# A change to a kernel

A Trainium2 kernel in raw Bass. Each change is traced through the code before it is run; then its result is given, and at the end why.

## The inputs

From the reference program:

~~~python
kernel_name = 'mk_cond_resid_d1_seqx_r2_6301cc'
_drawn_inputs = setup_inputs
def setup_inputs(seed: int=0):
    np.random.seed(seed)
    _w = jnp.asarray
    def _rec_inputs():
        import jax
        import jax.numpy as jnp
        _rk = jax.random.key(seed)
        x = -0.0002928 + 1 * jax.random.normal(jax.random.fold_in(_rk, 1), (8, 512, 512), jnp.float32)
        _lenS = 512 - jax.random.randint(jax.random.fold_in(_rk, 7), (8,), 0, max(1, 512 // 4) + 1, jnp.int32)
        _lenS2 = 512 - jax.random.randint(jax.random.fold_in(_rk, 8), (8,), 0, max(1, 512 // 4) + 1, jnp.int32)
        cond_1024 = 0.0061147 + 1.02565 * jax.random.normal(jax.random.fold_in(_rk, 11), (8, 512), jnp.float32)
        return (x, cond_1024)
    x, cond_1024 = _rec_inputs()
    def _L0_cond_setup():
        import jax, jax.numpy as jnp
        import numpy as np
        D_MODEL = 512
        NUM_HEADS = 16
        HEAD_DIM = D_MODEL // NUM_HEADS
        def _split_heads(t):
            B, S, _ = t.shape
            return t.reshape(B, S, NUM_HEADS, HEAD_DIM).transpose(0, 2, 1, 3)
        key = jax.random.key(seed)
        ks = jax.random.split(key, 8)
        B, S = (4, 512)
        scale = 1.0 / np.sqrt(D_MODEL)
        return {'x': jax.random.normal(ks[0], (B, S, D_MODEL), jnp.float32), 'tokens': jax.random.normal(ks[1], (B, 1, D_MODEL), jnp.float32), 'Wq': jax.random.normal(ks[2], (D_MODEL, D_MODEL), jnp.float32) * scale, 'bq': jnp.zeros((D_MODEL,), jnp.float32), 'Wk': jax.random.normal(ks[3], (D_MODEL, D_MODEL), jnp.float32) * scale, 'bk': jnp.zeros((D_MODEL,), jnp.float32), 'Wv': jax.random.normal(ks[4], (D_MODEL, D_MODEL), jnp.float32) * scale, 'bv': jnp.zeros((D_MODEL,), jnp.float32)}
    _L0_cond_all = _L0_cond_setup()
    _L0_cond_in = {k: v for k, v in _L0_cond_all.items() if k in ('Wq', 'bq', 'Wk', 'bk', 'Wv', 'bv')}
    del _L0_cond_all
    return {'x': x, 'cond_1024': cond_1024, 'L0_cond_Wq': _L0_cond_in['Wq'], 'L0_cond_bq': _L0_cond_in['bq'], 'L0_cond_Wk': _L0_cond_in['Wk'], 'L0_cond_bk': _L0_cond_in['bk'], 'L0_cond_Wv': _L0_cond_in['Wv'], 'L0_cond_bv': _L0_cond_in['bv']}
def setup_inputs(seed=0):
    import zlib
    import numpy as np
    out = dict(_drawn_inputs(seed))
    spreads = {'L0_cond_bq': (0.0, 0.38), 'L0_cond_bk': (0.0, 0.8), 'L0_cond_bv': (0.0, 0.1)}
    factors = {}
    for name, (base, spread) in spreads.items():
        noise = np.random.default_rng([zlib.crc32(name.encode()), seed]).standard_normal(out[name].shape)
        drawn = base * np.exp(spread * noise) if base else spread * noise
        out[name] = jnp.asarray(drawn.astype(out[name].dtype))
    for name, factor in factors.items():
        out[name] = (out[name] * factor).astype(out[name].dtype)
    return out
~~~

## The kernel

This version passes the check below. Parts that the changes do not touch are left out, as marked.

~~~python
from contextlib import ExitStack
import concourse.bass as bass
from concourse import mybir
F32 = mybir.dt.float32
F32R = mybir.dt.float32r
ALU = mybir.AluOpType
ACT = mybir.ActivationFunctionType
AXX = mybir.AxisListType.X
P = 128
B, S, D = 8, 512, 512
H, HD = 16, 32
KC = D // P
G = B * KC
NSLOT = 3
NB = 2
SLOTS = 16
SCALE = float(HD) ** -0.5
FIN = 4
HALF = S // 2
WARM, V_AHEAD, Q_LO_BEHIND, OPENING = 4, 8, 22, 25
FIRST_ORDER = ((0, 0, 6), (1, 0, 3), (0, 6, 12), (1, 3, 12))
FIRST_MAXIMA = (0, 1, 1, 1, 2, 1, 1, 1, 1, 1, 1, 1, 1, 1, 1, 1)
MAX_LEAD = 9
FIRST_PROJ = (1, 2, 3, 3, 3, 3, 3, 2, 2, 2, 2, 2, 2, 2, 2, 2)
PROJ = (1, 1, 2, 2, 3, 3, 3, 3, 3, 3, 3, 2, 2, 2, 2, 1)
VALUES_AT, TOTALS_BEHIND = 1, 1
TURN_AT = 8
V_AT, X_COND_AT, X_AT, Q_HI_AT, K_HI_AT = 6, 2, 4, 10, 16
Q_LO_AT, K_LO_AT = 11, 17
FINISH_AT = (1, 1, 1, 1)
SUMS_AT = (4, 6)
BIAS_AT = 3
EARLY = 7
MAXIMA = ((1, 1, 1, 2, 1, 0, 2, 0, 1, 1, 1, 1, 2, 1, 0, 2),
          (1, 1, 2, 1, 1, 1, 0, 2, 0, 2, 0, 2, 1, 1, 1, 1),
# ... lines 36 to 39 left out
LATE = (("q", 28), ("k", 28), ("q", 29), ("k", 29), ("q", 30), ("k", 30), ("q", 31), ("k", 31),
        ("v", 28), ("v", 29), ("v", 30), ("v", 31))
LATE_PROJ = ((1, 0, 3, 4, 4, 3, 3, 3, 0, 4, 1, 2, 3, 1, 2, 4),
# ... lines 43 to 46 left out
LATE_HI = ((4, 10), (15, 22), (31, 34), (39, 43))
LATE_LO = ((5, 13), (16, 24), (32, 34), (40, 47))
LATE_V = (50, 57, 67, 69)
END_VALUES_AT = ((5, 13), (15,), (3, 7))
END_TURN_AT = 5
END_SUMS_AT = 11
POOL_ADDS = 2
END_BANKS = ((1, 7, 3), (2, 12, 4))
LAST_EARLY = (0, 1)
LAST_ORDER = (0, 2, 3)
def cond_attention(nc, xT, condT, wqT, wkT, wvT, biasT, outT):
    with ExitStack() as ctx:
        def sb(name, shape, dt=F32):
            return ctx.enter_context(nc.sbuf_tensor(name, shape, dt))
        def sem(name):
            return ctx.enter_context(nc.semaphore(name))
        Qs = sb("Qs", [P, NSLOT, 4, S], F32R)
        Ks = sb("Ks", [P, NSLOT, 4, S], F32R)
        Pt = sb("Pt", [P, 6, 4, S])
        A = sb("A", [P, 4, S])
        room = nc.sbuf_base
        sb("weights", [P, 6, KC, D])
        after = room + 4 * 4 * KC * D
# ... lines 70 to 73 left out
        Pt2 = nc.alloc_sbuf_tensor_at("Pt2", [P, KC, 4, S], F32, offset=room)
        A2 = nc.alloc_sbuf_tensor_at("A2", [P, 4, S], F32, offset=after)
        ends = nc.alloc_sbuf_tensor_at("ends", [P, 4, S], F32, offset=after + 4 * KC * D)
        Xh = sb("Xh", [P, 2, KC, S], F32R)
        Xl = sb("Xl", [P, 2, KC, S], F32R)
        V = sb("V", [P, 2, KC, D])
        xr = sb("xr", [P, 2, S])
        hi = sb("hi", [P, 2, S], F32R)
        lo = sb("lo", [P, 2, S], F32R)
        res = sb("res", [P, S])
        rr = sb("rr", [P, S])
        ot = sb("ot", [P, S])
        rc = sb("rc", [P, 16])
        mf = sb("mf", [P, 2, 16])
        mx = sb("mx", [P, 2, 32], F32R)
        mt = sb("mt", [P, 2, 32])
# ... lines 90 to 92 left out
        sel = sb("sel", [P, 32])
        part_sums = sb("part_sums", [P, 2, 4, 16])
# ... lines 95 to 97 left out
        bank = [ctx.enter_context(nc.psum_tensor(f"bank{i}", [P, 512], F32)) for i in range(8)]
        MXB = bank[0:2]
        STB = bank[2:4]
        OB = bank[4:6]
        RB = bank[6:8]
# ... lines 103 to 109 left out
        d_ks = sem("d_ks")
        d_res = sem("d_res")
        d_res_last = sem("d_res_last")
        d_out = sem("d_out")
        p_sel = sem("p_sel")
        p_ks = sem("p_ks")
        p_cT = sem("p_cT")
# ... lines 117 to 120 left out
        p_a = sem("p_a")
# ... lines 122 to 128 left out
        a_e = sem("a_e")
        v_c = sem("v_c")
# ... lines 131 to 136 left out
        v_mx = sem("v_mx")
        v_mt = sem("v_mt")
        v_s = sem("v_s")
        v_f = sem("v_f")
# ... lines 141 to 152 left out
        t_pv = sem("t_pv")
        t_l = sem("t_l")
# ... lines 155 to 158 left out
        AHEAD = {("q", 1): STB[0], ("k", 1): STB[1]}
        def ring_bank(use):
            return AHEAD[use] if use in AHEAD else RB[turns[use] % NB]
        def freed(use):
            kind, g = use
            return {"q": (v_lo, 2 * g + 1), "k": (v_lo, 2 * g + 2), "v": (a_v, g + 1)}[kind]
        def v_bank():
            return ring_bank(("v", G - 1))
        def other_bank():
            return ring_bank(("v", G - 2))
# ... lines 169 to 178 left out
        def st_bank(u):
            return (STB + [v_bank(), MXB[1]])[st_bank_of[u]] if u >= SLOTS * (G - 3) else STB[st_bank_of[u]]
        def o_bank(g):
            return {G - 3: other_bank(), G - 2: OB[1], G - 1: OB[0]}[g] if g >= G - 3 else OB[g % 2]
        def sums_bank(g):
            return MXB[0] if g == G - 2 else o_bank(G - 3)
        def hi_part(qk, g):
            return A[:, qk, :].bitcast(F32R) if g == 1 else hi[:, qk, :]
        def lo_part(qk, g):
            return A[:, 2 + qk, :].bitcast(F32R) if g == 1 else lo[:, qk, :]
        def parts_before(g):
            return {0: None, 1: None, 2: 0}.get(g, g - 1)
        def stack_home(g):
            if g < G - 4:
                return g % NSLOT, g // NSLOT + 1
            return (NSLOT, 1) if g == G - 4 else ((g - 4) % NSLOT, (g - 4) // NSLOT + 2)
        def stack_before(g):
            return g - NSLOT if g < G - 4 else g - 4
        def stack_landed(e, qk, g):
            home, n = stack_home(g)
            e.wait_ge(d_st[home][qk], 16 * (3 * n + (n - 1 if qk == 0 else 0)))
        def stacked(qk, g):
            home, _ = stack_home(g)
            return (Xh, Xl)[qk][:, 0, :, :] if home == NSLOT else (Qs, Ks)[qk][:, home, :, :]
        def maxima_at(t, n):
            return FIRST_MAXIMA[n] if t == 0 else 1 if t < G - EARLY else MAXIMA[t - (G - EARLY)][n] if t < G - 1 else 0
        def exponentials(g):
            return Pt2 if g in (G - 3, G - 1) else Pt
        def added_up(g):
            return {G - 4: V[:, 0, :, :], G - 3: A2[:, :, :], G - 1: V[:, 0, :, :]}.get(g, A[:, :, :])
        def res_rows(g):
            i = g - (G - 4)
            return (hi, lo)[i // 2][:, i % 2, :].bitcast(F32) if i >= 0 else res[:, :]
        def out_rows(g):
            return ends[:, g - (G - 4), :] if g >= G - 4 else ot[:, :]
        def st_unit(g, kc, j):
            return SLOTS * g + 4 * kc + j + 1
        def finished(g, i):
            return FIN * g + i
        def due(t, n, at, ahead, first=0):
            g = t - at // SLOTS + ahead
            return g if n == at % SLOTS and first <= g < G else None
        def projected(t, n, at, late_at):
            for g in (t + 3, t + 2):
                if 3 <= g < G - 4 and SLOTS * (g - 3) + at == SLOTS * t + n:
                    return g
            for g, slot in enumerate(late_at, G - 4):
                if SLOTS * (G - EARLY) + slot == SLOTS * t + n:
                    return g
            return None
        def tensor_program(e):
            order = []
            def take(use):
                if use in AHEAD:
                    return ring_bank(use)
                turns[use] = len(order)
                order.append(use)
                if len(order) > NB:
                    e.wait_ge(*freed(order[-1 - NB]))
                return ring_bank(use)
            def x_wait(b, kc):
                if b == 0:
                    e.wait_ge(v_x, kc + 1)
                else:
                    e.wait_ge(p_x, KC * (b - 1) + kc + 1)
# ... lines 244 to 262 left out
            def weights_wait(qk, c, i):
                if i == 0:
                    e.wait_ge(a_w, 2 * c + qk + 1)
                elif i == 2 and c < 2:
                    e.wait_ge(v_w, 2 * c + qk + 1)
                elif i == 2:
                    e.wait_ge(p_w, KC + 2 * (c - 2) + qk + 1)
            def warm_up():
                e.wait_ge(v_c, 1)
                for i in range(WARM):
                    e.matmul(MXB[0][:, 0:256], res[:, 0:P], res[:, 0:256], start=True, stop=True)
            def condition():
                e.wait_ge(p_cT, 1)
                for kc in range(KC):
                    e.wait_ge(d_w[2][kc], 16)
                for kc in range(KC):
                    m = e.matmul(OB[1][32 * kc:32 * kc + 32, :], cT[:, kc, :], wraw[2][:, kc, :], start=True, stop=True)
                m.then_inc(t_tc, 1)
            def condition_sum(bk):
                e.wait_ge(p_sel, 5)
                e.wait_ge(a_tc, 1)
                for c in range(KC):
                    for j in range(4):
                        m = e.matmul(bk[32 * j:32 * j + 32, 32 + c * B:32 + (c + 1) * B],
                                     rr[:, c * P + 32 * j:c * P + 32 * j + 32], sel[:, 0:B], start=True, stop=True)
                m.then_inc(t_vb, 1)
# ... lines 289 to 303 left out
            def project(kind, g, n):
                if kind == "v":
                    project_v(g, n)
                else:
                    project_qk("qk".index(kind), g, n)
# ... lines 309 to 342 left out
            def values(g, chunks):
                b, c = divmod(g, KC)
                if 0 in chunks:
                    if g == G - 3:
                        e.wait_ge(v_ml, 1)
                    elif g >= G - 2:
                        e.wait_ge(v_f, finished(g - 3, FIN))
                    elif g >= 2:
                        e.wait_ge(v_f, finished(g - 2, FIN))
                if g == 1 and 0 in chunks:
                    e.wait_ge(v_vb, 1)
                for kc in chunks:
                    if c == 0:
                        e.wait_ge(a_v, KC * b + kc + 1)
                    e.wait_ge(a_e, st_unit(g, kc, 3))
                    for j in range(4):
                        h = 4 * c + j
                        m = e.matmul(o_bank(g)[32 * j:32 * j + 32, :], V[:, b % 2, kc, h * HD:(h + 1) * HD],
                                     exponentials(g)[:, kc, j, :], start=(kc == 0), stop=(kc == KC - 1))
                    m.then_inc(t_pv, 1)
            def totals(g, bk):
                e.wait_ge(v_s, 2 * (g + 1))
                for j in range(4):
                    m = e.matmul(bk[32 * j:32 * j + 32, 0:16], sel[:, :], part_sums[:, g % 2, j, :],
                                 start=True, stop=True)
                m.then_inc(t_l, 1)
            def end_totals(g):
                e.wait_ge(v_mx, SLOTS * G)
                e.wait_ge(v_f, finished(g - 1, 1))
                totals(g, MXB[0])
            def last_sums(g, parts):
                for kc in parts:
                    if kc == 0:
                        if g == G - 1:
                            e.wait_ge(v_f, finished(G - 3, FIN))
                            e.wait_ge(v_a, 1)
                        else:
                            e.wait_ge(v_f, finished(G - 3, 1))
                            e.wait_ge(p_a, 3 * g + POOL_ADDS)
                    else:
                        e.wait_ge(a_e, st_unit(g, kc, 3))
                    for j in range(4):
                        m = e.matmul(sums_bank(g)[32 * j:32 * j + 32, :], ones[:, :],
                                     added_up(g)[:, j, :] if kc == 0 else exponentials(g)[:, kc, j, :],
                                     start=(kc == 0), stop=(kc == KC - 1))
                if KC - 1 in parts:
                    m.then_inc(t_l, 1)
            warm_up()
            for qk, n0, n1 in FIRST_ORDER:
# ... lines 392 to 409 left out
            for t in range(G):
# ... lines 411 to 417 left out
                for n in range(SLOTS):
# ... lines 419 to 432 left out
                        u, held = u + 1, None
                    for k, g, p in todo:
                        project(k, g, p)
                    if i < 0 and n == VALUES_AT and t >= 1:
                        values(t - 1, range(TOTALS_BEHIND))
                        if t >= 2:
                            e.wait_ge(v_mx, u - 1)
                            totals(t - 2, MXB[u % 2])
                            held = t - 2
                        values(t - 1, range(TOTALS_BEHIND, KC))
                        if t == 1:
                            condition_sum(OB[1])
                    elif i < 0:
                        pass
                    elif i == 0 and n == END_VALUES_AT[i][0]:
                        values(t - 1, (0, 1, 2, 3) if len(END_VALUES_AT[i]) == 1 else (0, 1))
# ... lines 449 to 463 left out
        def scalar_program(e):
            def w_hi(qk, c):
                e.wait_ge(d_w[qk][c], 16)
                e.activation(Wh[:, qk, c, :], wraw[qk][:, c, :], ACT.Copy).then_inc(a_w, 1)
            def wv_hi(kc):
                e.wait_ge(d_w[2][kc], 16)
                e.activation(Wvh[:, kc, :], wraw[2][:, kc, :], ACT.Copy).then_inc(a_wv, 1)
            def x0_hi(kc):
                e.wait_ge(d_x0[kc], 16)
                e.activation(Xh[:, 0, kc, :], xraw[:, kc, :], ACT.Identity, bias=cond[:, kc, 0:1]).then_inc(a_x, 1)
            def x_cond(b, kc):
                n = KC * (b - 1) + kc
                x = xr[:, n % 2, :]
                e.wait_ge(d_x[n % 2], 16 * (n // 2 + 1))
                e.activation(x, x, ACT.Identity, bias=cond[:, kc, b:b + 1]).then_inc(a_xc, 1)
            def x_hi(b, kc):
                n = KC * (b - 1) + kc
                e.wait_ge(a_xc, n + 1)
                if b >= 2 and kc == 0:
                    e.wait_ge(t_pj, 2 * KC * (b - 1))
                    e.wait_ge(t_vj, KC * (b - 1))
                e.activation(Xh[:, b % 2, kc, :], xr[:, n % 2, :], ACT.Copy).then_inc(a_x, 1)
            def copy_part():
                e.wait_ge(t_tc, 1)
                e.activation(rr[:, :], OB[1][:, :], ACT.Copy).then_inc(a_tc, 1)
            def qk_hi(qk, g):
                b, c = divmod(g, KC)
                e.wait_ge(t_pj, 2 * g + qk + 1)
                if qk == 0 and g == 0:
                    e.wait_ge(v_b2, 1)
                if (before := parts_before(g)) is not None:
                    stack_landed(e, qk, before)
                e.activation(hi_part(qk, g), ring_bank(("qk"[qk], g))[:, :], ACT.Identity,
                             bias=b2[:, qk, c:c + 1]).then_inc(a_hi, 1)
            def v_copy(g):
                b, c = divmod(g, KC)
                e.wait_ge(t_vj, g + 1)
                if b >= 2 and c == 0:
                    e.wait_ge(t_pv, KC * KC * (b - 1))
                e.activation(V[:, b % 2, c, :], ring_bank(("v", g))[:, :], ACT.Copy).then_inc(a_v, 1)
            def exps(g, n):
                kc, j = divmod(n, 4)
                u = SLOTS * g + n
                if n == 0 and g == G - 3:
                    e.wait_ge(t_pj, 2 * G)
                elif j == 0 and g >= 1 and g != G - 3:
                    before = g - 1 if g < G - 3 else g - 2
                    e.wait_ge(t_pv, KC * before + kc + 1)
                    e.wait_ge(p_a, 3 * before + max(kc, 1))
                if g == 0 and j == 3 and kc < 2:
                    e.wait_ge(p_w, KC + 3 + kc)
                e.wait_ge(t_st, u + 1)
                e.activation(exponentials(g)[:, kc, j, :], st_bank(u)[:, :], ACT.Exp, scale=SCALE).then_inc(a_e, 1)
            e.dma_start(cond[:, :, :], condT).then_inc(d_c, 16)
            e.wait_ge(v_c, 1)
            e.activation(rc[:, :], res[:, 0:16], ACT.Copy)
            e.wait_ge(d_c, 16)
            x0_hi(0)
            w_hi(0, 0)
# ... lines 523 to 570 left out
            e.wait_ge(d_res_last, 64)
            e.activation(half, half, ACT.Identity, bias=vb[:, c, b:b + 1]).then_inc(a_rb, 1)
            e.wait_ge(p_h, 1)
            e.dma_start(outT[b, c * P:(c + 1) * P, 0:HALF], out_rows(g)[:, 0:HALF]).then_inc(d_out, 16)
        def vector_program(e):
            def w_lo(qk, c):
                e.wait_ge(a_w, 2 * c + qk + 1)
                e.tensor_tensor(Wl[:, qk, c, :], wraw[qk][:, c, :], Wh[:, qk, c, :].bitcast(F32),
                                ALU.subtract).then_inc(v_w, 1)
            def x0_lo(kc):
                e.wait_ge(a_x, kc + 1)
                e.scalar_tensor_tensor(Xl[:, 0, kc, :], xraw[:, kc, :], cond[:, kc, 0:1], Xh[:, 0, kc, :].bitcast(F32),
                                       ALU.add, ALU.subtract).then_inc(v_x, 1)
            def no_maxima(sl):
                e.memset(Qs[96:128, sl, :, :].bitcast(F32), 0.0).then_inc(v_z, 1)
            def value_bias(bk):
                e.wait_ge(t_vb, 1)
                e.tensor_tensor(vb[:, :, :], bqk[:, 2, :].unsqueeze(2).to_broadcast([P, KC, B]),
                                bk[:, 32:32 + KC * B].rearrange("p (c b) -> p c b", b=B), ALU.subtract).then_inc(v_vb, 1)
            def qk_lo(qk, g):
                b, c = divmod(g, KC)
                if qk == 0 and g == 0:
                    e.wait_ge(v_b2, 1)
                e.wait_ge(a_hi, 2 * g + qk + 1)
                if (before := parts_before(g)) is not None:
                    stack_landed(e, qk, before)
                e.scalar_tensor_tensor(lo_part(qk, g), ring_bank(("qk"[qk], g))[:, :], b2[:, qk, c:c + 1],
                                       hi_part(qk, g).bitcast(F32), ALU.add, ALU.subtract).then_inc(v_lo, 1)
            def row_maxima(u):
                g, m = divmod(u, SLOTS)
                qc, j = divmod(m, 4)
                if m == 0 and g >= 2:
                    e.wait_ge(p_ml, g - 1)
                if m == 0 and g == G - 1:
                    e.wait_ge(a_v, G - 1)
                to = other_bank() if g == G - 1 else mf[:, g % 2, :]
                e.wait_ge(t_mx, u + 1)
                e.reduce_max(to[:, 4 * j + qc:4 * j + qc + 1], MXB[u % 2][:, :], AXX).then_inc(v_mx, 1)
            def last_parts():
                e.wait_ge(v_mx, SLOTS * G)
                e.wait_ge(v_mt, G - 2)
                m, g = other_bank()[:, 0:16], G - 1
                e.tensor_copy(mx[:, g % 2, 0:16], m).then_inc(v_mh, 1)
                e.wait_ge(v_mh, 1)
                e.tensor_tensor(mx[:, g % 2, 16:32], m, mx[:, g % 2, 0:16].bitcast(F32),
                                ALU.subtract).then_inc(v_ml, 1)
            def maxima_turned(g):
                if g < G - 1:
                    e.wait_ge(p_ml, g + 1)
                else:
                    e.wait_ge(v_ml, 1)
                if g >= 2:
                    e.wait_ge(d_mr[g % 2], 64 * (g // 2))
                e.transpose(mt[:, g % 2, :], mx[:, g % 2, :].bitcast(F32)).then_inc(v_mt, 1)
            def key_sums(g, i):
                if i == 0:
                    e.wait_ge(p_a, 3 * (g + 1))
                    if g >= 2:
                        e.wait_ge(t_l, g - 1)
                e.tensor_reduce(part_sums[:, g % 2, 2 * i:2 * i + 2, :].rearrange("p j n -> p (j n)"),
                                added_up(g)[:, 2 * i:2 * i + 2, :].rearrange("p j (n i) -> p (j n) i", i=32), AXX, ALU.add,
                                apply_transpose=True).then_inc(v_s, 1)
            def sums_inverted(g, bk):
                e.wait_ge(t_l, g + 1)
                if g >= 1:
                    e.wait_ge(v_f, finished(g - 1, FIN))
                e.reciprocal(rc[:, :], bk[:, 0:16]).then_inc(v_f, 1)
            def last_sums_inverted(g):
                e.wait_ge(t_l, g + 1)
                e.wait_ge(v_f, finished(g - 1, FIN))
                e.transpose(rr[:, :], sums_bank(g)[:, :]).then_inc(v_s, 1)
                e.wait_ge(v_s, g + G - 1)
                e.reciprocal(rc[:, :], rr[:, :].rearrange("p (n i) -> p n i", i=32)[:, :, 0]).then_inc(v_f, 1)
            def add_first():
                e.wait_ge(v_s, 2 * (G - 3))
                e.wait_ge(a_e, st_unit(G - 1, 1, 3))
                e.tensor_tensor(added_up(G - 1), Pt2[:, 0, :, :], Pt2[:, 1, :, :], ALU.add).then_inc(v_a, 1)
            def inverse_turned(g):
                e.wait_ge(v_f, finished(g, 1))
                e.transpose(rr[:, :].rearrange("p (n i) -> p n i", i=32),
                            rc[:, :].unsqueeze(2).to_broadcast([P, 16, 32])).then_inc(v_f, 1)
            def normalised(g):
                O = o_bank(g)
                e.wait_ge(v_f, finished(g, 2))
                e.wait_ge(t_pv, KC * (g + 1))
                e.tensor_tensor(O[:, :], O[:, :], rr[:, :], ALU.mult).then_inc(v_f, 1)
            def added(g):
                O = o_bank(g)
                b, c = divmod(g, KC)
                e.wait_ge(v_f, finished(g, 3))
                if g == 0:
                    e.wait_ge(v_vb, 1)
                if g < G - 4:
                    e.wait_ge(d_res, 16 * (g + 1))
                else:
                    e.wait_ge(d_res_last, 64)
                if 1 <= g < G - 4:
                    e.wait_ge(d_out, 16 * g)
                e.scalar_tensor_tensor(out_rows(g), O[:, :], vb[:, c, b:b + 1], res_rows(g),
                                       ALU.add, ALU.add).then_inc(v_f, 1)
            def last_finished():
                g = G - 1
                O, out = o_bank(g), out_rows(g)
                b, c = divmod(g, KC)
                e.wait_ge(v_f, finished(g, 2))
                e.wait_ge(t_pv, KC * (g + 1))
                e.tensor_tensor(out[:, 0:HALF], O[:, 0:HALF], rr[:, 0:HALF], ALU.mult).then_inc(v_h, 1)
                e.tensor_tensor(O[:, HALF:S], O[:, HALF:S], rr[:, HALF:S], ALU.mult).then_inc(v_f, 1)
                e.wait_ge(v_f, finished(g, 3))
                e.wait_ge(d_res_last, 64)
                e.scalar_tensor_tensor(out[:, HALF:S], O[:, HALF:S], vb[:, c, b:b + 1], res_rows(g)[:, HALF:S],
                                       ALU.add, ALU.add).then_inc(v_f, 1)
            e.memset(res[:, 0:256], 0.0).then_inc(v_c, 1)
            e.memset(cT[:, :, :], 0.0).then_inc(v_c, 1)
            e.memset(ones[:, :], 1.0).then_inc(v_c, 1)
            no_maxima(0)
            e.wait_ge(d_c, 16)
# ... lines 688 to 693 left out
            e.wait_ge(d_b, 16)
            e.tensor_tensor(b2[:, :, :], bqk[:, 0:2, :], bqk[:, 0:2, :], ALU.add).then_inc(v_b2, 1)
            w_lo(0, 1)
            qk_lo(0, 0)
# ... lines 698 to 710 left out
            u = OPENING
            for t in range(G - 1):
                for n in range(SLOTS):
                    if (t, n) == (1, BIAS_AT):
                        value_bias(OB[1])
                    for _ in range(maxima_at(t, n)):
                        row_maxima(u)
                        u += 1
                    if t < G - 2 and (g := due(t, n, TURN_AT if t < G - 3 else END_TURN_AT, 1, 1)) is not None:
                        maxima_turned(g)
                    if (g := projected(t, n, Q_LO_AT, [at[0] for at in LATE_LO])) is not None:
                        qk_lo(0, g)
                    if t < G - 3 and (g := due(t, n, FINISH_AT[0], -2)) is not None:
                        sums_inverted(g, MXB[u % 2])
                    if t < G - 3 and (g := due(t, n, FINISH_AT[1], -2)) is not None:
                        inverse_turned(g)
                    if t < G - 3 and (g := due(t, n, FINISH_AT[2], -2)) is not None:
                        normalised(g)
                    if t < G - 3 and (g := due(t, n, FINISH_AT[3], -2)) is not None:
                        added(g)
                    if (g := projected(t, n, K_LO_AT, [at[1] for at in LATE_LO])) is not None:
                        qk_lo(1, g)
                    if t < G - 3 and (g := due(t, n, SUMS_AT[0], -1)) is not None:
# ... lines 734 to 736 left out
            def finish(g):
                sums_inverted(g, MXB[0])
                inverse_turned(g)
                normalised(g)
                added(g)
# ... lines 742 to 758 left out
        def pool_program(e):
            def w_lo(c):
                for qk in (0, 1):
                    e.wait_ge(a_w, 2 * c + qk + 1)
                    e.tensor_tensor(Wl[:, qk, c, :], wraw[qk][:, c, :], Wh[:, qk, c, :].bitcast(F32),
                                    ALU.subtract).then_inc(p_w, 1)
            def x_lo(b, kc):
                n = KC * (b - 1) + kc
                e.wait_ge(a_x, KC + n + 1)
                e.tensor_tensor(Xl[:, b % 2, kc, :], xr[:, n % 2, :], Xh[:, b % 2, kc, :].bitcast(F32),
                                ALU.subtract).then_inc(p_x, 1)
            def parts(g):
                e.wait_ge(v_mx, SLOTS * (g + 1))
                if g >= 2:
                    e.wait_ge(v_mt, g - 1)
                e.tensor_copy(mx[:, g % 2, 0:16], mf[:, g % 2, :]).then_inc(p_mh, 1)
                e.wait_ge(p_mh, g + 1)
                e.tensor_tensor(mx[:, g % 2, 16:32], mf[:, g % 2, :], mx[:, g % 2, 0:16].bitcast(F32),
                                ALU.subtract).then_inc(p_ml, 1)
            def add(g, kc):
# ... lines 779 to 781 left out
                if kc == 1 and g == G - 4:
                    e.wait_ge(t_pv, KC * (G - KC))
                elif kc == 1 and g == G - 3:
                    e.wait_ge(t_vj, G)
# ... lines 786 to 789 left out
                if kc > 1:
                    e.wait_ge(p_a, 3 * g + kc - 1)
                e.wait_ge(a_e, st_unit(g, kc, 3))
                sums, ex = added_up(g), exponentials(g)
                e.tensor_tensor(sums, ex[:, 0, :, :] if kc == 1 else sums, ex[:, kc, :, :], ALU.add).then_inc(p_a, 1)
            e.memset(sel[:, :], 0.0).then_inc(p_sel, 1)
            for j in range(4):
                e.wait_ge(p_sel, j + 1)
# ... lines 798 to 803 left out
            e.wait_ge(d_c, 16)
            e.wait_ge(v_c, 2)
            e.tensor_copy(cT[:, :, 0:B], cond[:, :, :]).then_inc(p_cT, 1)
            for kc in range(KC):
# ... lines 808 to 836 left out
        def sync_program(e):
            def w(i, n):
                e.dma_start(wraw[i][:, n, :], wdram[i][n]).then_inc(d_w[i][n], 16)
            def load_x0(kc):
                e.dma_start(xraw[:, kc, :], xT[0, kc * P:(kc + 1) * P, :]).then_inc(d_x0[kc], 16)
            def stack(qk, g):
                sl, _ = stack_home(g)
                dst = stacked(qk, g)
                if g >= NSLOT and g != G - 4 and qk == 0:
                    e.wait_ge(t_st, SLOTS * (stack_before(g) + 1))
                if g >= NSLOT and g != G - 4 and qk == 0:
                    e.dma_start(dst[96:98, :, :].bitcast(F32),
                                dst[98:100, :, :].bitcast(F32)).then_inc(d_st[sl][qk], 16)
                e.wait_ge(a_hi, 2 * g + qk + 1)
                for r in ((0, 1), (0, 2))[qk]:
                    e.dma_start(dst[r:96:3, :, :].bitcast(F32),
                                hi_part(qk, g).bitcast(F32)).then_inc(d_st[sl][qk], 16)
                e.wait_ge(v_lo, 2 * g + qk + 1)
                r = (2, 1)[qk]
                e.dma_start(dst[r:96:3, :, :].bitcast(F32),
                            lo_part(qk, g).bitcast(F32)).then_inc(d_st[sl][qk], 16)
            def maxima_rows(g):
                if g >= NSLOT and g != G - 4:
                    e.wait_ge(t_st, SLOTS * (stack_before(g) + 1))
                e.wait_ge(v_mt, g + 1)
                rows = stacked(0, g)[96:98, :, :].rearrange("h j (q a i) -> h (j q) a i", a=4, i=32)
                for a in range(4 if g > 0 else 2):
                    e.dma_start(rows[:, :, a, :].bitcast(F32),
                                mt[32 * a:32 * a + 32, g % 2, :]).then_inc(d_mr[g % 2], 16)
            def load_x(b, kc):
                n = KC * (b - 1) + kc
                if n >= 2:
                    e.wait_ge(p_x, n - 1)
                e.dma_start(xr[:, n % 2, :], xT[b, kc * P:(kc + 1) * P, :]).then_inc(d_x[n % 2], 16)
            def load_res(g):
                b, c = divmod(g, KC)
                if g >= G - 4:
                    for qk in (0, 1):
                        stack_landed(e, qk, G - 1)
                elif g >= 1:
                    e.wait_ge(v_f, finished(g - 1, FIN))
                e.dma_start(res_rows(g), xT[b, c * P:(c + 1) * P, :]).then_inc(d_res if g < G - 4 else d_res_last, 16)
            def store(g):
                b, c = divmod(g, KC)
                e.wait_ge(v_f, finished(g, FIN))
                e.dma_start(outT[b, c * P:(c + 1) * P, :], out_rows(g)).then_inc(d_out, 16)
            load_x0(0)
            w(0, 0)
            load_x0(1)
            w(1, 0)
# ... lines 887 to 908 left out
            for t in range(G - 3):
                b, kc = divmod(t + 3, KC)
                if b + 1 < B and t >= 1:
                    load_x(b + 1, kc)
                if t >= 2:
                    load_res(t - 2)
                if 1 <= t <= G - EARLY:
                    stack(0, t + 2)
                    stack(1, t + 2)
                if t >= 2:
                    store(t - 2)
                if t == G - EARLY:
                    e.wait_ge(t_pj, 2 * (G - KC))
# ... lines 922 to 929 left out
                maxima_rows(t + 1)
                if t == G - EARLY:
                    stack(1, t + 3)
            load_res(G - 5)
            maxima_rows(G - 2)
            for g in range(G - 4, G):
                load_res(g)
# ... lines 937 to 939 left out
            g = G - 1
            b, c = divmod(g, KC)
            e.wait_ge(v_f, finished(g, FIN))
            e.dma_start(outT[b, c * P:(c + 1) * P, HALF:S], out_rows(g)[:, HALF:S]).then_inc(d_out, 16)
            e.wait_ge(d_out, 16 * (G + 1))
        block = ctx.enter_context(nc.Block())
        @block.tensor
        def _(e):
            tensor_program(e)
        @block.scalar
        def _(e):
            scalar_program(e)
        @block.vector
        def _(e):
            vector_program(e)
        @block.gpsimd
        def _(e):
            pool_program(e)
        @block.sync
        def _(e):
            sync_program(e)
def kernel(x, cond_1024, L0_cond_Wq, L0_cond_bq, L0_cond_Wk, L0_cond_bk, L0_cond_Wv, L0_cond_bv):
# ... lines 962 to 964 left out
    def rows(a):
        return np.ascontiguousarray(np.asarray(a))
    def heads_inner(a):
        a = np.asarray(a)
        return a.reshape(KC, 4, HD, -1).transpose(0, 2, 1, 3).reshape(a.shape)
    def chunks(a):
        return a.reshape(KC, P, KC, P).transpose(2, 1, 0, 3).reshape(KC, P, D)
# ... lines 972 to 981 left out
    args = [nc.dram_tensor(n, a.shape, mybir.dt.from_np(a.dtype), kind="ExternalInput").ap()
            for n, a in arrays.items()]
    out = nc.dram_tensor("outT", (B, D, S), F32, kind="ExternalOutput").ap()
# ... lines 985 to 988 left out
~~~

## The check

Each version is built for the chip and then run in the instruction-level simulator with its race detector on. The run must end, and the outputs must be finite and agree with the reference within bounds. A version can fail by a data race, a semaphore race, a deadlock, NaN or inf, wrong values, a read of memory that it has not written, or a refusal by the build. The simulator fills memory that was never written with NaN and refuses most reads of bytes that still belong to an earlier tile.

## Change 1, to the kernel above

~~~diff
--- before.py
+++ after.py
@@ -16,6 +16,8 @@
 SLOTS = 16
 SCALE = float(HD) ** -0.5
 FIN = 4
+NCHUNK = 6
+RING_END = 25
 HALF = S // 2
 WARM, V_AHEAD, Q_LO_BEHIND, OPENING = 4, 8, 22, 25
 FIRST_ORDER = ((0, 0, 6), (1, 0, 3), (0, 6, 12), (1, 3, 12))
@@ -24,12 +26,12 @@
 FIRST_PROJ = (1, 2, 3, 3, 3, 3, 3, 2, 2, 2, 2, 2, 2, 2, 2, 2)
 PROJ = (1, 1, 2, 2, 3, 3, 3, 3, 3, 3, 3, 2, 2, 2, 2, 1)
 VALUES_AT, TOTALS_BEHIND = 1, 1
+LONG_AT, LONG_BEHIND = (1, 9), 0
 TURN_AT = 8
 V_AT, X_COND_AT, X_AT, Q_HI_AT, K_HI_AT = 6, 2, 4, 10, 16
 Q_LO_AT, K_LO_AT = 11, 17
-FINISH_AT = (1, 1, 1, 1)
+FINISH_AT = 1
 SUMS_AT = (4, 6)
-BIAS_AT = 3
 EARLY = 7
 MAXIMA = ((1, 1, 1, 2, 1, 0, 2, 0, 1, 1, 1, 1, 2, 1, 0, 2),
           (1, 1, 2, 1, 1, 1, 0, 2, 0, 2, 0, 2, 1, 1, 1, 1),
@@ -62,7 +64,7 @@
             return ctx.enter_context(nc.semaphore(name))
         Qs = sb("Qs", [P, NSLOT, 4, S], F32R)
         Ks = sb("Ks", [P, NSLOT, 4, S], F32R)
-        Pt = sb("Pt", [P, 6, 4, S])
+        Pt = sb("Pt", [P, NCHUNK, 4, S])
         A = sb("A", [P, 4, S])
         room = nc.sbuf_base
         sb("weights", [P, 6, KC, D])
@@ -80,10 +82,9 @@
         xr = sb("xr", [P, 2, S])
         hi = sb("hi", [P, 2, S], F32R)
         lo = sb("lo", [P, 2, S], F32R)
-        res = sb("res", [P, S])
+        res = sb("res", [P, 2, S])
         rr = sb("rr", [P, S])
-        ot = sb("ot", [P, S])
-        rc = sb("rc", [P, 16])
+        rc = sb("rc", [P, 2, 16])
         mf = sb("mf", [P, 2, 16])
         mx = sb("mx", [P, 2, 32], F32R)
         mt = sb("mt", [P, 2, 32])
@@ -110,7 +111,7 @@
         d_ks = sem("d_ks")
         d_res = sem("d_res")
         d_res_last = sem("d_res_last")
-        d_out = sem("d_out")
+        d_out = [sem(f"d_out{i}") for i in range(2)]
         p_sel = sem("p_sel")
         p_ks = sem("p_ks")
         p_cT = sem("p_cT")
@@ -202,19 +203,40 @@
             return (Xh, Xl)[qk][:, 0, :, :] if home == NSLOT else (Qs, Ks)[qk][:, home, :, :]
         def maxima_at(t, n):
             return FIRST_MAXIMA[n] if t == 0 else 1 if t < G - EARLY else MAXIMA[t - (G - EARLY)][n] if t < G - 1 else 0
-        def exponentials(g):
-            return Pt2 if g in (G - 3, G - 1) else Pt
+        def in_ring(g, kc):
+            return KC * (g - 1 if g == G - 2 else g) + kc
+        def exponentials(g, kc):
+            return Pt2[:, kc, :, :] if g in (G - 3, G - 1) else Pt[:, in_ring(g, kc) % NCHUNK, :, :]
         def added_up(g):
             return {G - 4: V[:, 0, :, :], G - 3: A2[:, :, :], G - 1: V[:, 0, :, :]}.get(g, A[:, :, :])
         def res_rows(g):
             i = g - (G - 4)
-            return (hi, lo)[i // 2][:, i % 2, :].bitcast(F32) if i >= 0 else res[:, :]
+            return (hi, lo)[i // 2][:, i % 2, :].bitcast(F32) if i >= 0 else res[:, g % 2, :]
         def out_rows(g):
-            return ends[:, g - (G - 4), :] if g >= G - 4 else ot[:, :]
+            return ends[:, g - (G - 4), :] if g >= G - 4 else res[:, g % 2, :]
         def st_unit(g, kc, j):
             return SLOTS * g + 4 * kc + j + 1
+        def finish_of(t):
+            if t >= RING_END:
+                return (t - 2,)
+            return {0: (t - 2,), 1: (t - 2, t - 1), 2: ()}[t % 3] if t >= 3 else {1: (0,)}.get(t, ())
+        def burst_slot(t):
+            return VALUES_AT if t >= RING_END else (LONG_AT[0], LONG_AT[1], None)[t % 3]
+        def burst_of(t):
+            if t >= RING_END:
+                return [(t - 1, kc) for kc in range(KC)]
+            first = {0: KC * t - 6, 1: KC * t - 4}[t % 3]
+            return [divmod(i, KC) for i in range(first, first + NCHUNK)]
+        def finish_turns():
+            n = 0
+            for t in range(G - 3):
+                gs = [g for g in finish_of(t) if g < G - 5]
+                for i, g in [(1, g) for g in gs] + [(i, g) for g in gs for i in (2, 3, 4)]:
+                    n += 1
+                    yield (g, i), n
+        turn_of = dict(finish_turns())
         def finished(g, i):
-            return FIN * g + i
+            return turn_of[g, i] if g < G - 5 else FIN * g + i
         def due(t, n, at, ahead, first=0):
             g = t - at // SLOTS + ahead
             return g if n == at % SLOTS and first <= g < G else None
@@ -270,7 +292,7 @@
             def warm_up():
                 e.wait_ge(v_c, 1)
                 for i in range(WARM):
-                    e.matmul(MXB[0][:, 0:256], res[:, 0:P], res[:, 0:256], start=True, stop=True)
+                    e.matmul(MXB[0][:, 0:256], res[:, 0, 0:P], res[:, 0, 0:256], start=True, stop=True)
             def condition():
                 e.wait_ge(p_cT, 1)
                 for kc in range(KC):
@@ -358,12 +380,12 @@
                     for j in range(4):
                         h = 4 * c + j
                         m = e.matmul(o_bank(g)[32 * j:32 * j + 32, :], V[:, b % 2, kc, h * HD:(h + 1) * HD],
-                                     exponentials(g)[:, kc, j, :], start=(kc == 0), stop=(kc == KC - 1))
+                                     exponentials(g, kc)[:, j, :], start=(kc == 0), stop=(kc == KC - 1))
                     m.then_inc(t_pv, 1)
-            def totals(g, bk):
+            def totals(g, bk, at=0):
                 e.wait_ge(v_s, 2 * (g + 1))
                 for j in range(4):
-                    m = e.matmul(bk[32 * j:32 * j + 32, 0:16], sel[:, :], part_sums[:, g % 2, j, :],
+                    m = e.matmul(bk[32 * j:32 * j + 32, at:at + 16], sel[:, :], part_sums[:, g % 2, j, :],
                                  start=True, stop=True)
                 m.then_inc(t_l, 1)
             def end_totals(g):
@@ -383,7 +405,7 @@
                         e.wait_ge(a_e, st_unit(g, kc, 3))
                     for j in range(4):
                         m = e.matmul(sums_bank(g)[32 * j:32 * j + 32, :], ones[:, :],
-                                     added_up(g)[:, j, :] if kc == 0 else exponentials(g)[:, kc, j, :],
+                                     added_up(g)[:, j, :] if kc == 0 else exponentials(g, kc)[:, j, :],
                                      start=(kc == 0), stop=(kc == KC - 1))
                 if KC - 1 in parts:
                     m.then_inc(t_l, 1)
@@ -433,15 +455,18 @@
                         u, held = u + 1, None
                     for k, g, p in todo:
                         project(k, g, p)
-                    if i < 0 and n == VALUES_AT and t >= 1:
-                        values(t - 1, range(TOTALS_BEHIND))
-                        if t >= 2:
-                            e.wait_ge(v_mx, u - 1)
-                            totals(t - 2, MXB[u % 2])
-                            held = t - 2
-                        values(t - 1, range(TOTALS_BEHIND, KC))
+                    if i < 0 and n == burst_slot(t) and t >= 1:
+                        burst, ends_now = burst_of(t), finish_of(t)
+                        behind = TOTALS_BEHIND if len(ends_now) == 1 else LONG_BEHIND
                         if t == 1:
                             condition_sum(OB[1])
+                        for k, (g, kc) in enumerate(burst):
+                            if k == behind:
+                                e.wait_ge(v_mx, u - 1)
+                                for at, total in enumerate(ends_now):
+                                    totals(total, MXB[u % 2], 16 * at)
+                                held = ends_now[-1]
+                            values(g, (kc,))
                     elif i < 0:
                         pass
                     elif i == 0 and n == END_VALUES_AT[i][0]:
@@ -506,17 +531,20 @@
                 u = SLOTS * g + n
                 if n == 0 and g == G - 3:
                     e.wait_ge(t_pj, 2 * G)
-                elif j == 0 and g >= 1 and g != G - 3:
-                    before = g - 1 if g < G - 3 else g - 2
-                    e.wait_ge(t_pv, KC * before + kc + 1)
-                    e.wait_ge(p_a, 3 * before + max(kc, 1))
+                elif j == 0 and g == G - 1:
+                    e.wait_ge(t_pv, KC * (G - 3) + kc + 1)
+                    e.wait_ge(p_a, 3 * (G - 3) + max(kc, 1))
+                elif j == 0 and g != G - 3 and in_ring(g, kc) >= NCHUNK:
+                    before, k = divmod(in_ring(g, kc) - NCHUNK, KC)
+                    e.wait_ge(t_pv, KC * before + k + 1)
+                    e.wait_ge(p_a, 3 * before + max(k, 1))
                 if g == 0 and j == 3 and kc < 2:
                     e.wait_ge(p_w, KC + 3 + kc)
                 e.wait_ge(t_st, u + 1)
-                e.activation(exponentials(g)[:, kc, j, :], st_bank(u)[:, :], ACT.Exp, scale=SCALE).then_inc(a_e, 1)
+                e.activation(exponentials(g, kc)[:, j, :], st_bank(u)[:, :], ACT.Exp, scale=SCALE).then_inc(a_e, 1)
             e.dma_start(cond[:, :, :], condT).then_inc(d_c, 16)
             e.wait_ge(v_c, 1)
-            e.activation(rc[:, :], res[:, 0:16], ACT.Copy)
+            e.activation(rc[:, 0, :], res[:, 0, 0:16], ACT.Copy)
             e.wait_ge(d_c, 16)
             x0_hi(0)
             w_hi(0, 0)
@@ -571,7 +599,7 @@
             e.wait_ge(d_res_last, 64)
             e.activation(half, half, ACT.Identity, bias=vb[:, c, b:b + 1]).then_inc(a_rb, 1)
             e.wait_ge(p_h, 1)
-            e.dma_start(outT[b, c * P:(c + 1) * P, 0:HALF], out_rows(g)[:, 0:HALF]).then_inc(d_out, 16)
+            e.dma_start(outT[b, c * P:(c + 1) * P, 0:HALF], out_rows(g)[:, 0:HALF]).then_inc(d_out[g % 2], 16)
         def vector_program(e):
             def w_lo(qk, c):
                 e.wait_ge(a_w, 2 * c + qk + 1)
@@ -630,42 +658,40 @@
                 e.tensor_reduce(part_sums[:, g % 2, 2 * i:2 * i + 2, :].rearrange("p j n -> p (j n)"),
                                 added_up(g)[:, 2 * i:2 * i + 2, :].rearrange("p j (n i) -> p (j n) i", i=32), AXX, ALU.add,
                                 apply_transpose=True).then_inc(v_s, 1)
-            def sums_inverted(g, bk):
-                e.wait_ge(t_l, g + 1)
-                if g >= 1:
-                    e.wait_ge(v_f, finished(g - 1, FIN))
-                e.reciprocal(rc[:, :], bk[:, 0:16]).then_inc(v_f, 1)
+            def sums_inverted(g, bk, at=0, last=0):
+                e.wait_ge(t_l, max(g, last) + 1)
+                if finished(g, 1) > 1:
+                    e.wait_ge(v_f, finished(g, 1) - 1)
+                e.reciprocal(rc[:, g % 2, :], bk[:, at:at + 16]).then_inc(v_f, 1)
             def last_sums_inverted(g):
                 e.wait_ge(t_l, g + 1)
                 e.wait_ge(v_f, finished(g - 1, FIN))
                 e.transpose(rr[:, :], sums_bank(g)[:, :]).then_inc(v_s, 1)
                 e.wait_ge(v_s, g + G - 1)
-                e.reciprocal(rc[:, :], rr[:, :].rearrange("p (n i) -> p n i", i=32)[:, :, 0]).then_inc(v_f, 1)
+                e.reciprocal(rc[:, g % 2, :], rr[:, :].rearrange("p (n i) -> p n i", i=32)[:, :, 0]).then_inc(v_f, 1)
             def add_first():
                 e.wait_ge(v_s, 2 * (G - 3))
                 e.wait_ge(a_e, st_unit(G - 1, 1, 3))
                 e.tensor_tensor(added_up(G - 1), Pt2[:, 0, :, :], Pt2[:, 1, :, :], ALU.add).then_inc(v_a, 1)
             def inverse_turned(g):
-                e.wait_ge(v_f, finished(g, 1))
+                e.wait_ge(v_f, finished(g, 2) - 1)
                 e.transpose(rr[:, :].rearrange("p (n i) -> p n i", i=32),
-                            rc[:, :].unsqueeze(2).to_broadcast([P, 16, 32])).then_inc(v_f, 1)
+                            rc[:, g % 2, :].unsqueeze(2).to_broadcast([P, 16, 32])).then_inc(v_f, 1)
             def normalised(g):
                 O = o_bank(g)
-                e.wait_ge(v_f, finished(g, 2))
+                e.wait_ge(v_f, finished(g, 3) - 1)
                 e.wait_ge(t_pv, KC * (g + 1))
                 e.tensor_tensor(O[:, :], O[:, :], rr[:, :], ALU.mult).then_inc(v_f, 1)
             def added(g):
                 O = o_bank(g)
                 b, c = divmod(g, KC)
-                e.wait_ge(v_f, finished(g, 3))
+                e.wait_ge(v_f, finished(g, 4) - 1)
                 if g == 0:
                     e.wait_ge(v_vb, 1)
                 if g < G - 4:
                     e.wait_ge(d_res, 16 * (g + 1))
                 else:
                     e.wait_ge(d_res_last, 64)
-                if 1 <= g < G - 4:
-                    e.wait_ge(d_out, 16 * g)
                 e.scalar_tensor_tensor(out_rows(g), O[:, :], vb[:, c, b:b + 1], res_rows(g),
                                        ALU.add, ALU.add).then_inc(v_f, 1)
             def last_finished():
@@ -680,7 +706,7 @@
                 e.wait_ge(d_res_last, 64)
                 e.scalar_tensor_tensor(out[:, HALF:S], O[:, HALF:S], vb[:, c, b:b + 1], res_rows(g)[:, HALF:S],
                                        ALU.add, ALU.add).then_inc(v_f, 1)
-            e.memset(res[:, 0:256], 0.0).then_inc(v_c, 1)
+            e.memset(res[:, 0, 0:256], 0.0).then_inc(v_c, 1)
             e.memset(cT[:, :, :], 0.0).then_inc(v_c, 1)
             e.memset(ones[:, :], 1.0).then_inc(v_c, 1)
             no_maxima(0)
@@ -711,8 +737,6 @@
             u = OPENING
             for t in range(G - 1):
                 for n in range(SLOTS):
-                    if (t, n) == (1, BIAS_AT):
-                        value_bias(OB[1])
                     for _ in range(maxima_at(t, n)):
                         row_maxima(u)
                         u += 1
@@ -720,14 +744,15 @@
                         maxima_turned(g)
                     if (g := projected(t, n, Q_LO_AT, [at[0] for at in LATE_LO])) is not None:
                         qk_lo(0, g)
-                    if t < G - 3 and (g := due(t, n, FINISH_AT[0], -2)) is not None:
-                        sums_inverted(g, MXB[u % 2])
-                    if t < G - 3 and (g := due(t, n, FINISH_AT[1], -2)) is not None:
-                        inverse_turned(g)
-                    if t < G - 3 and (g := due(t, n, FINISH_AT[2], -2)) is not None:
-                        normalised(g)
-                    if t < G - 3 and (g := due(t, n, FINISH_AT[3], -2)) is not None:
-                        added(g)
+                    if (t, n) == (1, burst_slot(1)):
+                        value_bias(OB[1])
+                    if t < G - 3 and n == burst_slot(t):
+                        for at, g in enumerate(finish_of(t)):
+                            sums_inverted(g, MXB[u % 2], 16 * at, finish_of(t)[-1])
+                        for g in finish_of(t):
+                            inverse_turned(g)
+                            normalised(g)
+                            added(g)
                     if (g := projected(t, n, K_LO_AT, [at[1] for at in LATE_LO])) is not None:
                         qk_lo(1, g)
                     if t < G - 3 and (g := due(t, n, SUMS_AT[0], -1)) is not None:
@@ -790,8 +815,8 @@
                 if kc > 1:
                     e.wait_ge(p_a, 3 * g + kc - 1)
                 e.wait_ge(a_e, st_unit(g, kc, 3))
-                sums, ex = added_up(g), exponentials(g)
-                e.tensor_tensor(sums, ex[:, 0, :, :] if kc == 1 else sums, ex[:, kc, :, :], ALU.add).then_inc(p_a, 1)
+                sums = added_up(g)
+                e.tensor_tensor(sums, exponentials(g, 0) if kc == 1 else sums, exponentials(g, kc), ALU.add).then_inc(p_a, 1)
             e.memset(sel[:, :], 0.0).then_inc(p_sel, 1)
             for j in range(4):
                 e.wait_ge(p_sel, j + 1)
@@ -873,13 +898,17 @@
                 if g >= G - 4:
                     for qk in (0, 1):
                         stack_landed(e, qk, G - 1)
-                elif g >= 1:
-                    e.wait_ge(v_f, finished(g - 1, FIN))
+                elif g >= 2:
+                    e.wait_ge(d_out[g % 2], 16 * (g // 2))
                 e.dma_start(res_rows(g), xT[b, c * P:(c + 1) * P, :]).then_inc(d_res if g < G - 4 else d_res_last, 16)
             def store(g):
                 b, c = divmod(g, KC)
                 e.wait_ge(v_f, finished(g, FIN))
-                e.dma_start(outT[b, c * P:(c + 1) * P, :], out_rows(g)).then_inc(d_out, 16)
+                e.dma_start(outT[b, c * P:(c + 1) * P, :], out_rows(g)).then_inc(d_out[g % 2], 16)
+            def rows_loaded(t):
+                if t > RING_END:
+                    return (t - 2,)
+                return {0: (), 1: (t - 1,), 2: (t - 1, t)}[t % 3] if t < RING_END - 1 else ()
             load_x0(0)
             w(0, 0)
             load_x0(1)
@@ -910,12 +939,12 @@
                 b, kc = divmod(t + 3, KC)
                 if b + 1 < B and t >= 1:
                     load_x(b + 1, kc)
-                if t >= 2:
-                    load_res(t - 2)
+                for g in rows_loaded(t):
+                    load_res(g)
                 if 1 <= t <= G - EARLY:
                     stack(0, t + 2)
                     stack(1, t + 2)
-                if t >= 2:
+                if len(finish_of(t)) == 1 and t >= 3:
                     store(t - 2)
                 if t == G - EARLY:
                     e.wait_ge(t_pj, 2 * (G - KC))
@@ -930,6 +959,9 @@
                 maxima_rows(t + 1)
                 if t == G - EARLY:
                     stack(1, t + 3)
+                if t < 3 or len(finish_of(t)) == 2:
+                    for g in finish_of(t):
+                        store(g)
             load_res(G - 5)
             maxima_rows(G - 2)
             for g in range(G - 4, G):
@@ -940,8 +972,9 @@
             g = G - 1
             b, c = divmod(g, KC)
             e.wait_ge(v_f, finished(g, FIN))
-            e.dma_start(outT[b, c * P:(c + 1) * P, HALF:S], out_rows(g)[:, HALF:S]).then_inc(d_out, 16)
-            e.wait_ge(d_out, 16 * (G + 1))
+            e.dma_start(outT[b, c * P:(c + 1) * P, HALF:S], out_rows(g)[:, HALF:S]).then_inc(d_out[g % 2], 16)
+            for i in range(2):
+                e.wait_ge(d_out[i], 16 * (G // 2 + i))
         block = ctx.enter_context(nc.Block())
         @block.tensor
         def _(e):
~~~

### Trace

1. The diff, hunk by hunk.
   - Constants: `NCHUNK = 6`, `RING_END = 25`, `LONG_AT`, `LONG_BEHIND`; scalar `FINISH_AT`; `BIAS_AT` gone.
   - `Pt` keeps six chunks, now a ring. `res` becomes [P,2,S], `ot` is gone, `rc` becomes [P,2,16].
   - `d_out` becomes two semaphores; `d_res` stays one.
   - New helpers: `in_ring`, `exponentials(g, kc)`, `finish_of`, `burst_slot`, `burst_of`, `turn_of`. `out_rows` now equals `res_rows` for g < 28.
   - Tensor: warm-up reads `res[:, 0]`; `totals` takes a column; bursts of six chunks; `condition_sum` precedes the burst.
   - Scalar: `exps` waits by ring position; the last half store uses `d_out[g % 2]`.
   - Vector: finish steps wait by turn number; `value_bias` moves; the `d_out` wait leaves `added`.
   - Pool: `add` reads ring chunks.
   - Sync: `load_res` waits on `d_out[g % 2]` instead of `v_f`; new `rows_loaded`; stores move; the final wait is split.

2. Chunk coverage. t=1 has first=0: chunks 0..5 (g0 all, g1 kc 0,1). t=3 has 6..11, t=4 has 12..17, t=6 has 18..23, and t=24 has 90..95. From t=25 a burst is group t-1 whole. Residue 2 gives slot `None`, so `burst_of` is never called there. `t_pv` counts chunks in order without a gap.

3. Can the ring deadlock? Chunk 6 (t=1, slots 8..11) waits `t_pv >= 1`, produced by the burst at slot 9. That burst needs `a_e` 24, which is slots 0..7 only. Two score banks allow slots 8 and 9 to be issued first. At t=3, slot 0 needs chunk 6, produced by the burst at slot 1, whose inputs 6..11 are t=1 and t=2 exponentials. At t=4, chunks 16 and 17 reuse 10 and 11 (done at t=3), and chunk 18 at slot 8 reuses 12, produced at slot 9. At t=25, chunk 100 reuses 94, done at t=24. For g=30, `in_ring` is 116; minus six is 110, (27,2), so it waits 111. No cycle appears in the printed lines; `scores` is left out.

4. Turn numbers. `finish_of` gives 0 at t=1, 1 at t=3, (2,3) at t=4, 4 at t=6, (20,21) at t=22, 22 at t=24, 23 at t=25, and 26 at t=28. That is 27 groups and 108 turns, so `finished(27,1)` = 109 continues. For the pair (2,3): (2,1)=9, (3,1)=10, (2,2)=11, (2,3)=12, (2,4)=13, (3,2)=14. `inverse_turned(3)` waits 13, after `normalised(2)` read `rr` at 12. `rc[:, 0]` and `rc[:, 1]` keep the two inverses apart. These match.

5. Is the totals bank shared safely? At t=4, `totals(2)` and `totals(3)` write columns 0:16 and 16:32 of `MXB[u % 2]` after `v_mx >= u - 1`. The first reciprocal waits `t_l >= max(2,3)+1 = 4`, so no Vector read meets a TensorE write there. `held` is 3, whose first turn, 10, follows both reciprocals. The line using `held` is left out. `totals(3)` needs `v_s >= 8`, produced at slots 4 and 6 of t=4, before slot 9.

6. Output banks. At t=4, `values(4, (0,))` waits `finished(2,4)` = 13. Vector reaches 13 after `normalised(2)` needs `t_pv >= 12` (done at t=3) and `added(2)` needs `d_res >= 48`. `totals` come at k=0, so they do not sit behind that wait. `normalised(3)` needs 16, issued before g4. No cycle.

7. Condition sum. At t=1 slot 9, `condition_sum(OB[1])` reads `rr` and raises `t_vb`. Vector's `value_bias` waits for it before `inverse_turned(0)` overwrites `rr`. `values(1, (0,))` waits `v_vb >= 1` before overwriting `OB[1]`. Closed by those two waits.

8. `V` reuse. `v_copy(8)` waits `t_pv >= 16`, now met at t=4 slot 9. Its placement is left out, so nothing is concluded.

9. Row buffers. `added(g)` writes `res[:, g % 2]` in place, `store(g)` waits `v_f` turn (g,4), and `load_res(g+2)` waits `d_out[g % 2] >= 16 * (g // 2 + 1)`. Only one store per parity can be outstanding then, so that semaphore is exact. Final counts: 16 even stores make 256; 15 odd stores plus two halves make 272 = 16 * 17. Both match.

10. The single `d_res`. Schedule of `rows_loaded`: t=1 (0), t=2 (1,2), t=3 (), t=4 (3), t=5 (4,5), t=23 (22,23), t=26 (24). Are two loads in flight together? Before, `load_res(g)` waited `v_f >= finished(g - 1, FIN)`, and `added(g-1)` had waited `d_res >= 16 * g`, so load g-1 had landed before load g was issued. That wait is removed.
    At t=2, `load_res(1)` has no wait. `load_res(2)` waits `d_out[0] >= 16`, meaning store(0) is done, which implies only load 0 (`d_res >= 16`). Load 1 into `res[:, 1]` and load 2 into `res[:, 0]` are then both outstanding, and each adds 16 to `d_res`.

11. Does anything else order them? Both sit on the sync queue, with only the `d_out[0]` wait between. The Trainium skill's DMA page says completion is not FIFO per issuing engine, and that two in-flight DMAs sharing one semaphore let a wait pass on the later one's increments; it asks for one semaphore per in-flight slot. `added(1)` at t=3 waits `d_res >= 32`. From 16, that value can be met by load 2's 16, or a mixture, while load 1 has not landed. `added(1)` would then read `res[:, 1]` early.

12. Middle and last pairs. At t=5, store(3) was issued after `added(3)` (`d_res >= 64`), so load 3 has landed. Load 4 waits `d_out[0] >= 32` and load 5 waits `d_out[1] >= 32`; neither concerns the other. `added(4)` waits 80 with loads 4 and 5 outstanding. Loads 22 and 23 at t=23 repeat it, with `added(22)` waiting 368. `added(2)` waiting 48 covers both loads and is exact. The fault is in every pair's first wait.

13. Weighing. Ring, turn counts, banks and `d_out` close on printed lines. The remaining fault is the ambiguous wait on `d_res`, first at `added(1)`; it is structural on every schedule because the increments of loads 1 and 2 are unordered. The dependent unordered read of `res[:, 1]` is its consequence, so a semaphore race is expected as the first report. A pass would require same-queue DMA completions to count as ordered.

Verdict before the run: it fails with a semaphore race (chance of passing: 14 in 100).

### Result

The version passed the check.

## Why change 1 passed

A near version failed with a semaphore race:

~~~text
SemaphoreRace: SP (I-8732) waits for semaphore $133 d_out >= 48, which can be met by SP (I-8726) (incremented it to 48) and also by SP (I-8728) (incremented it to 64): on hardware the wait may pass after either.
~~~

From that version to this one:

~~~diff
--- before.py
+++ after.py
@@ -112,5 +112,5 @@
         d_res = sem("d_res")
         d_res_last = sem("d_res_last")
-        d_out = sem("d_out")
+        d_out = [sem(f"d_out{i}") for i in range(2)]
         p_sel = sem("p_sel")
         p_ks = sem("p_ks")
@@ -600,5 +600,5 @@
             e.activation(half, half, ACT.Identity, bias=vb[:, c, b:b + 1]).then_inc(a_rb, 1)
             e.wait_ge(p_h, 1)
-            e.dma_start(outT[b, c * P:(c + 1) * P, 0:HALF], out_rows(g)[:, 0:HALF]).then_inc(d_out, 16)
+            e.dma_start(outT[b, c * P:(c + 1) * P, 0:HALF], out_rows(g)[:, 0:HALF]).then_inc(d_out[g % 2], 16)
         def vector_program(e):
             def w_lo(qk, c):
@@ -900,10 +900,10 @@
                         stack_landed(e, qk, G - 1)
                 elif g >= 2:
-                    e.wait_ge(d_out, 16 * (g - 1))
+                    e.wait_ge(d_out[g % 2], 16 * (g // 2))
                 e.dma_start(res_rows(g), xT[b, c * P:(c + 1) * P, :]).then_inc(d_res if g < G - 4 else d_res_last, 16)
             def store(g):
                 b, c = divmod(g, KC)
                 e.wait_ge(v_f, finished(g, FIN))
-                e.dma_start(outT[b, c * P:(c + 1) * P, :], out_rows(g)).then_inc(d_out, 16)
+                e.dma_start(outT[b, c * P:(c + 1) * P, :], out_rows(g)).then_inc(d_out[g % 2], 16)
             def rows_loaded(t):
                 if t > RING_END:
@@ -973,6 +973,7 @@
             b, c = divmod(g, KC)
             e.wait_ge(v_f, finished(g, FIN))
-            e.dma_start(outT[b, c * P:(c + 1) * P, HALF:S], out_rows(g)[:, HALF:S]).then_inc(d_out, 16)
-            e.wait_ge(d_out, 16 * (G + 1))
+            e.dma_start(outT[b, c * P:(c + 1) * P, HALF:S], out_rows(g)[:, HALF:S]).then_inc(d_out[g % 2], 16)
+            for i in range(2):
+                e.wait_ge(d_out[i], 16 * (G // 2 + i))
         block = ctx.enter_context(nc.Block())
         @block.tensor
~~~

The easiest place to break is row reuse. A pair turn issues `store(2)` and `store(3)` back to back. In the near version both raised the single `d_out`, to 48 and 64, and `load_res(4)` waited `16 * (g - 1)` = 48. The message names exactly these values, with both increments and the wait on SP; in the printed lines only `load_res(4)` waits for 48 on `d_out`. Were part of `store(3)`'s increments to count in place of `store(2)`'s, the wait would not show that `store(2)` has finished reading `res[:, 0]`.

This version waits `d_out[g % 2] >= 16 * (g // 2)`. For g=4 that is `d_out[0] >= 32`, fed only by stores 0 and 2, and `store(4)` stands behind `load_res(4)` in the SP program, so it cannot help to meet this wait. The deciding rule fits the message: with DMAs in flight on one semaphore that the waiting engine does not yet know to have landed, an increment that its wait does not count must be ordered after the wait or after the increments that it counts.

`d_res` stays shared. Loads 1 and 2 are issued with only a `d_out[0]` wait between them, and `added(1)` waits for 32. The checker reported nothing there. The DMA skill page calls two in-flight DMAs on one semaphore unsafe. The pass settles nothing about the chip; a chip run is not run.

The trace in hindsight. Steps 11 to 13 carried the miss. Step 11 reasoned from the skill page that `added(1)`'s wait for 32 may be met by load 2, step 12 extended it to every pair, and step 13 turned this into the expected report: "structural on every schedule". Step 13 also said that a pass would require same-queue DMA completions to count as ordered; the near version's message treats two DMAs issued on SP as unordered. That the checker applies the page's rule to this pair was assumed; the result refutes the forecast, though not the page's warning. The printed code does show that the old `v_f` wait which kept loads apart is gone, so step 10's observation stands, and the passing version still has that pattern. The forecast deserved less certainty.

Step 9 was right and held the real contrast: two semaphores by parity, with `load_res(g+2)` waiting on its own, leave one outstanding store each while the rows of `res` are reused. It did not work out what a single `d_out` would have done at the back-to-back stores. The ring, turn numbers and final counts of steps 2, 4 and 9 recount correctly.

To carry over. When a change batches DMA stores and lets buffer reloads wait on their completion, check that each store which a reload's count leaves out is ordered after that wait or after the stores that it counts; splitting the semaphore by buffer does this when one store per buffer is outstanding. A simulator pass does not clear a remaining shared DMA semaphore for the chip.
